# Peeling the first trip of every per-engine loop that started at index 0 and leaving out its start-up waits in the edge gather, running-max and layer-norm kernel

A Trainium2 kernel in raw Bass, reviewed for correctness before it was run.

## The reference

~~~python
import numpy as np
import jax
import jax.numpy as jnp
def _softmax(x, axis=-1):
    return jax.nn.softmax(x, axis=axis)
def _gelu(x):
    return jax.nn.gelu(x, approximate=True)
def _silu(x):
    return jax.nn.silu(x)
def _sigmoid(x):
    return jax.nn.sigmoid(x)
def _layernorm(x, axis=-1, eps=1e-05):
    m = jnp.mean(x, axis=axis, keepdims=True)
    v = jnp.var(x, axis=axis, keepdims=True)
    return (x - m) / jnp.sqrt(v + eps)
def _scatter_add(tgt, idx, src, axis=0):
    return tgt.at[idx].add(src)
def _segment_sum(src, seg, n):
    return jax.ops.segment_sum(src, seg, n)
kernel_name = 'mk_gnn_resnorm_d1_gnn_r8_14d9f1'
def setup_inputs(seed: int=0):
    np.random.seed(seed)
    _w = jnp.asarray
    def _rec_inputs():
        import jax
        import jax.numpy as jnp
        _gk = jax.random.key(seed)
        x = -0.0006008 + 1.001 * jax.random.normal(jax.random.fold_in(_gk, 1), (6250, 256), jnp.float32)
        src = jax.random.randint(jax.random.fold_in(_gk, 2), (100000,), 0, 6250, jnp.int32)
        dst = jax.random.randint(jax.random.fold_in(_gk, 3), (100000,), 0, 6250, jnp.int32)
        _o = jnp.argsort(dst, stable=True)
        src = src[_o]
        dst = dst[_o]
        return (x, src, dst)
    x, src, dst = _rec_inputs()
    def _L0_gnn_setup():
        import jax, jax.numpy as jnp
        import numpy as np
        N_NODES = 1250
        N_EDGES = 40000
        D = 256
        key = jax.random.key(seed)
        k1, k2, k3, k4, k5 = jax.random.split(key, 5)
        x = jax.random.normal(k1, (N_NODES, D), dtype=jnp.float32)
        src = jax.random.randint(k2, (N_EDGES,), 0, N_NODES, dtype=jnp.int32)
        dst = jax.random.randint(k3, (N_EDGES,), 0, N_NODES, dtype=jnp.int32)
        s = 1.0 / np.sqrt(D)
        theta_w = jax.random.uniform(k4, (D, D), jnp.float32, -s, s)
        theta_b = jnp.zeros((D,), jnp.float32)
        phi_w = jax.random.uniform(k5, (D, D), jnp.float32, -s, s)
        phi_b = jnp.zeros((D,), jnp.float32)
        return {'x': x, 'src': src, 'dst': dst, 'theta_w': theta_w, 'theta_b': theta_b, 'phi_w': phi_w, 'phi_b': phi_b}
    _L0_gnn_all = _L0_gnn_setup()
    _L0_gnn_in = {k: v for k, v in _L0_gnn_all.items() if k in ('theta_w', 'theta_b', 'phi_w', 'phi_b')}
    del _L0_gnn_all
    return {'x': x, 'src': src, 'dst': dst, 'L0_gnn_theta_w': _L0_gnn_in['theta_w'], 'L0_gnn_theta_b': _L0_gnn_in['theta_b'], 'L0_gnn_phi_w': _L0_gnn_in['phi_w'], 'L0_gnn_phi_b': _L0_gnn_in['phi_b']}
def reference(x, src, dst, L0_gnn_theta_w, L0_gnn_theta_b, L0_gnn_phi_w, L0_gnn_phi_b):
    import jax
    import jax.numpy as jnp
    def _L0_gnn_ref(x, src, dst, theta_w, theta_b, phi_w, phi_b):
        import jax, jax.numpy as jnp
        import numpy as np
        N_NODES = 1250
        N_EDGES = 40000
        D = 256
        x_src = x[src]
        x_dst = x[dst]
        theta_x = (x_dst - x_src) @ theta_w.T + theta_b
        phi_x = x_src @ phi_w.T + phi_b
        e = jax.nn.relu(theta_x + phi_x)
        out = jax.ops.segment_max(e, dst, num_segments=x.shape[0])
        return jnp.where(jnp.isfinite(out), out, 0.0)
    x = _layernorm(x + _L0_gnn_ref(x, src, dst, L0_gnn_theta_w, L0_gnn_theta_b, L0_gnn_phi_w, L0_gnn_phi_b), axis=-1)
    return x
_drawn_inputs = setup_inputs
def setup_inputs(seed=0):
    import zlib
    import numpy as np
    out = dict(_drawn_inputs(seed))
    spreads = {'L0_gnn_theta_b': (0.0, 0.1), 'L0_gnn_phi_b': (0.0, 0.1)}
    factors = {}
    for name, (base, spread) in spreads.items():
        noise = np.random.default_rng([zlib.crc32(name.encode()), seed]).standard_normal(out[name].shape)
        drawn = base * np.exp(spread * noise) if base else spread * noise
        out[name] = jnp.asarray(drawn.astype(out[name].dtype))
    for name, factor in factors.items():
        out[name] = (out[name] * factor).astype(out[name].dtype)
    return out
~~~

## The kernel before

This version passed the check below.

~~~python
from contextlib import ExitStack
import concourse.bass as bass
from concourse import mybir
P = 128
ALU = mybir.AluOpType
ACT = mybir.ActivationFunctionType
F32 = mybir.dt.float32
BF16 = mybir.dt.bfloat16
I32 = mybir.dt.int32
AX_X = mybir.AxisListType.X
FLT_MAX = 3.4028234663852886e38
EPS = 1e-5
XSLOTS = 7
GROUPS = (6, 6, 5)
OUT_HALF = 4
def build(nc, x, xt, src, dst, theta_t, phi_t, theta_b, phi_b, out):
    N, D = x.shape
    E = src.shape[0]
    NT = (N + P - 1) // P
    KC = D // P
    STEPS = (E + P - 1) // P
    U = sum(GROUPS)
    TURNS = STEPS // U
    FULL_P = E // STEPS
    REST = E - FULL_P * STEPS
    LOOP_A = min(TURNS, NT)
    assert STEPS % U == 0 and NT % XSLOTS == 0 and D % P == 0 and FULL_P == P - 1
    assert NT - LOOP_A <= XSLOTS and NT <= P
    CHUNKS = NT // XSLOTS
    START = [sum(GROUPS[:g]) for g in range(len(GROUPS))]
    ACC0 = (0, 6, 0)
    OUT_TURNS = (NT - 1) // (2 * OUT_HALF)
    assert OUT_TURNS * 2 * OUT_HALF == NT - 1
    LAST_ROWS = N - (NT - 1) * P
    HALF_STEPS = 5 * OUT_HALF + 1
    FAR = 1 << 20
    with ExitStack() as ctx:
        def sb(name, shape, dt=F32):
            return ctx.enter_context(nc.sbuf_tensor(name, shape, dt))
        def ps(name, shape):
            return ctx.enter_context(nc.psum_tensor(name, shape, F32))
        def sem(name):
            return ctx.enter_context(nc.semaphore(name))
        b_table = nc.dram_tensor("b_table", (NT * P, D), F32).ap()
        runmax = nc.dram_tensor("runmax", (P * STEPS, D), F32).ap()
        runmax_by_p = runmax.rearrange("(p k) d -> p k d", p=P)
        xt_sb = sb("xt_sb", [P, XSLOTS, KC, P])
        theta_sb = sb("theta_sb", [P, KC, D])
        diff_sb = sb("diff_sb", [P, KC, D])
        bias = sb("bias", [P, D])
        bias2 = sb("bias2", [P, D])
        x_sb = sb("x_sb", [P, NT, D])
        a_sb = sb("a_sb", [P, NT, D])
        rows = sb("rows", [P, U, D])
        hist = sb("hist", [P, U, D])
        idx = sb("idx", [P, STEPS + U], I32)
        stage = sb("stage", [P, U], I32)
        reset = sb("reset", [P, STEPS])
        hi = sb("hi", [P, STEPS], BF16)
        lo = sb("lo", [P, STEPS], BF16)
        hot_hi = sb("hot_hi", [P, U, NT], BF16)
        hot_lo = sb("hot_lo", [P, U, P], BF16)
        cols_i = sb("cols_i", [P, P], I32)
        part_i = sb("part_i", [P, 1], I32)
        cols = sb("cols", [P, P])
        cols_b = sb("cols_b", [P, P], BF16)
        part = sb("part", [P, 1])
        ident = sb("ident", [P, P])
        ones = sb("ones", [P, P])
        below = sb("below", [P, NT])
        zero_b = sb("zero_b", [P, P], BF16)
        small = sb("small", [P, 16])
        fix_row = sb("fix_row", [P, 1], I32)
        carry_on = sb("carry_on", [P, P])
        scanned = sb("scanned", [P, KC, P + 1])
        fix = sb("fix", [P, D])
        csum = sb("csum", [P, P])
        ends = sb("ends", [P, P])
        end_row = sb("end_row", [P, NT + 2 * OUT_HALF], I32)
        has = sb("has", [P, NT])
        end_stage = sb("end_stage", [P, 2, OUT_HALF], I32)
        stats = sb("stats", [P, 2 * OUT_HALF, 6])
        meanvar = sb("meanvar", [P, 2 * OUT_HALF, 2])
        sd = sb("sd", [P, 2 * OUT_HALF])
        eps = sb("eps", [P, 1])
        rstd = sb("rstd", [P, 2 * OUT_HALF])
        shift = sb("shift", [P, 2 * OUT_HALF])
        hist_flat = hist[:].rearrange("p u d -> p (u d)")
        dwin = hist_flat[:, 0:STEPS + 2].bitcast(I32)
        flag = hist_flat[:, 1000:1000 + STEPS]
        pos = hist_flat[:, 2000:2000 + STEPS]
        pos_i = hist_flat[:, 3000:3000 + STEPS].bitcast(I32)
        assert STEPS + 2 <= 1000 and (U - 1) * D >= 3000 + STEPS
        acc = ps("acc", [P, 12, D])
        ps_a = ps("ps_a", [P, 512])
        ps_h = ps("ps_h", [P, 512])
        def b_psum(j):
            return acc[:, 2 * j, :] if j < 6 else ps_a[:, 0:D]
        s_w = sem("weights_loaded")
        s_xt = [sem(f"xt_loaded{j}") for j in range(XSLOTS)]
        s_idx = sem("src_loaded")
        s_dst = sem("dst_loaded")
        s_bias = sem("bias_loaded")
        s_x = sem("x_loaded")
        s_iota = sem("iotas_made")
        s_diff = sem("diff_made")
        s_bmm = sem("b_tile_in_psum")
        s_bev = sem("b_tile_evacuated")
        s_bout = [sem(f"b_tile_written{j}") for j in range(XSLOTS)]
        s_prep = sem("prep_steps")
        s_pad = sem("pads_cleared")
        s_const = sem("constants_ready")
        s_cleared = sem("hist_psum_cleared")
        s_amm = sem("a_tile_in_psum")
        s_aev = sem("a_tile_evacuated")
        s_stage = [sem(f"indices_staged{g}") for g in range(len(GROUPS))]
        s_got = [sem(f"rows_gathered{g}") for g in range(len(GROUPS))]
        s_fold = sem("steps_folded")
        s_copied = [sem(f"maxima_copied{g}") for g in range(len(GROUPS))]
        s_hout = [sem(f"maxima_written{g}") for g in range(len(GROUPS))]
        s_hot = sem("one_hots_made")
        s_hotused = sem("one_hots_used")
        s_tail = sem("tail_steps")
        s_pe = sem("tail_products")
        s_fixin = sem("fix_rows_gathered")
        s_fixed = sem("fix_rows_ready")
        s_fixout = sem("fix_rows_written")
        s_ends = sem("end_rows_staged")
        s_end = [sem(f"end_rows_gathered{j}") for j in range(2 * OUT_HALF)]
        s_o = sem("output_steps")
        s_sd = sem("deviations_ready")
        s_scale = sem("scales_ready")
        s_norm = sem("tiles_normalised")
        s_out = [sem(f"output_written{h}") for h in range(2)]
        block = ctx.enter_context(nc.Block())
        @block.sync
        def _(sp):
            sp.dma_start(theta_sb[:], theta_t.rearrange("(c p) d -> p c d", p=P)).then_inc(s_w, 16)
            sp.dma_start(diff_sb[:], phi_t.rearrange("(c p) d -> p c d", p=P)).then_inc(s_w, 16)
            for j in range(XSLOTS):
                sp.dma_start(xt_sb[:, j], xt[j]).then_inc(s_xt[j], 16)
            with sp.Fori(1, CHUNKS) as c:
                for j in range(XSLOTS):
                    sp.wait_ge(s_bmm, c * XSLOTS - XSLOTS + j + 1)
                    sp.dma_start(xt_sb[:, j], xt[bass.ds(c * XSLOTS + j, 1)].rearrange("a p c n -> p (a c) n")
                                 ).then_inc(s_xt[j], 16)
            sp.wait_ge(s_pad, 1)
            full = x[0:(NT - 1) * P].rearrange("(t p) d -> p t d", p=P)
            sp.wait_ge(s_bmm, NT)
            sp.dma_start(x_sb[:, 0:NT - 1, :], full).then_inc(s_x, 16)
            sp.dma_start(x_sb[0:LAST_ROWS, NT - 1, :], x[(NT - 1) * P:N]).then_inc(s_x, 16)
            sp.wait_ge(s_amm, NT - LOOP_A)
            sp.dma_start(xt_sb[:, 0], xt[0]).then_inc(s_xt[0], 16)
            with sp.Fori(0, TURNS) as i:
                for g, n in enumerate(GROUPS):
                    sp.wait_ge(s_copied[g], i + 1)
                    sp.dma_start(runmax_by_p[:, bass.ds(i * U + START[g], n), :],
                                 hist[:, START[g]:START[g] + n, :]).then_inc(s_hout[g], 16)
                sp.wait_ge(s_amm, NT - LOOP_A + 1 + i)
                sp.dma_start(xt_sb[:, 0], xt[bass.ds(i + 1, 1)].rearrange("a p c n -> p (a c) n")
                             ).then_inc(s_xt[0], 16)
            out_tiles = out[0:(NT - 1) * P].rearrange("(t p) d -> p t d", p=P)
            with sp.Fori(0, OUT_TURNS) as c:
                for h in range(2):
                    sp.wait_ge(s_norm, c * 2 * OUT_HALF + (h + 1) * OUT_HALF)
                    sp.dma_start(out_tiles[:, bass.ds(c * 2 * OUT_HALF + h * OUT_HALF, OUT_HALF), :],
                                 hist[:, h * OUT_HALF:(h + 1) * OUT_HALF, :]).then_inc(s_out[h], 16)
            sp.wait_ge(s_norm, NT)
            sp.dma_start(out[(NT - 1) * P:N], hist[0:LAST_ROWS, 0, :]).then_inc(s_out[0], 16)
            sp.wait_ge(s_out[0], 16 * (OUT_TURNS + 1))
            sp.wait_ge(s_out[1], 16 * OUT_TURNS)
            sp.wait_ge(s_xt[0], 16 * (CHUNKS + TURNS + 1))
        @block.gpsimd
        def _(pool):
            nc.gpsimd.iota(cols_i[:], pattern=[[1, P]], base=0, channel_multiplier=0).then_inc(s_iota, 1)
            nc.gpsimd.iota(part_i[:], pattern=[[1, 1]], base=0, channel_multiplier=1).then_inc(s_iota, 1)
            nc.gpsimd.iota(pos_i, pattern=[[1, STEPS]], base=0, channel_multiplier=0).then_inc(s_iota, 1)
            for j in range(XSLOTS):
                pool.wait_ge(s_bout[j], 16 * CHUNKS)
            with pool.Fori(0, TURNS) as i:
                for g, n in enumerate(GROUPS):
                    pool.wait_ge(s_stage[g], i + 1)
                    pool.nop(nofuse=True)
                    for s in range(START[g], START[g] + n):
                        pool.indirect_dma_start(
                            out=rows[:, s, :], out_offset=None, in_=b_table,
                            in_offset=bass.IndirectOffsetOnAxis(ap=stage[:, s:s + 1], axis=0)
                        ).then_inc(s_got[g], 16)
            for g in range(len(GROUPS)):
                pool.wait_ge(s_hout[g], 16 * TURNS)
            pool.wait_ge(s_const, 1)
            pool.indirect_dma_start(
                out=fix[:], out_offset=None, in_=runmax,
                in_offset=bass.IndirectOffsetOnAxis(ap=fix_row[:], axis=0),
                bounds_check=E - 1, oob_is_err=False).then_inc(s_fixin, 16)
            pool.wait_ge(s_fixed, 1)
            pool.indirect_dma_start(
                out=runmax, out_offset=bass.IndirectOffsetOnAxis(ap=fix_row[:], axis=0), in_=fix[:],
                in_offset=None, bounds_check=E - 1, oob_is_err=False).then_inc(s_fixout, 16)
            pool.wait_ge(s_fixout, 16)
            def gather_ends(h, j):
                pool.indirect_dma_start(
                    out=rows[:, h * OUT_HALF + j, :], out_offset=None, in_=runmax,
                    in_offset=bass.IndirectOffsetOnAxis(ap=end_stage[:, h, j:j + 1], axis=0)
                ).then_inc(s_end[h * OUT_HALF + j], 16)
            with pool.Fori(0, OUT_TURNS) as c:
                for h in range(2):
                    pool.wait_ge(s_ends, 2 * c + h + 1)
                    pool.nop(nofuse=True)
                    for j in range(OUT_HALF):
                        gather_ends(h, j)
            pool.wait_ge(s_ends, 2 * OUT_TURNS + 1)
            gather_ends(0, 0)
        @block.scalar
        def _(act):
            act.wait_ge(s_pad, 1)
            act.dma_start(idx[0:FULL_P, 0:STEPS],
                          src[0:FULL_P * STEPS].rearrange("(p k) -> p k", k=STEPS)).then_inc(s_idx, 16)
            act.dma_start(idx[FULL_P:P, 0:REST],
                          src[FULL_P * STEPS:E].rearrange("(p k) -> p k", p=1)).then_inc(s_idx, 16)
            act.dma_start(dwin[0:FULL_P, 1:STEPS + 1],
                          dst[0:FULL_P * STEPS].rearrange("(p k) -> p k", k=STEPS)).then_inc(s_dst, 16)
            act.dma_start(dwin[FULL_P:P, 1:REST + 1],
                          dst[FULL_P * STEPS:E].rearrange("(p k) -> p k", p=1)).then_inc(s_dst, 16)
            ends_of_runs = dst[0:FULL_P * STEPS].rearrange("(p k) -> p k", k=STEPS)
            with nc.allow_non_contiguous_dma(reason="one number per partition"):
                act.dma_start(dwin[1:P, 0:1], ends_of_runs[:, STEPS - 1:STEPS]).then_inc(s_dst, 16)
                starts = dst[STEPS:FULL_P * STEPS].rearrange("(p k) -> p k", k=STEPS)
                act.dma_start(dwin[0:FULL_P - 1, STEPS + 1:STEPS + 2], starts[:, 0:1]).then_inc(s_dst, 16)
                act.dma_start(dwin[FULL_P - 1:FULL_P, STEPS + 1:STEPS + 2],
                              dst[FULL_P * STEPS:FULL_P * STEPS + 1].rearrange("(p k) -> p k", p=1)
                              ).then_inc(s_dst, 16)
            act.dma_start(bias[:], theta_b.rearrange("(a d) -> a d", a=1).broadcast_to([P, D])).then_inc(s_bias, 16)
            act.dma_start(bias2[:], phi_b.rearrange("(a d) -> a d", a=1).broadcast_to([P, D])).then_inc(s_bias, 16)
            with act.Fori(0, CHUNKS) as c:
                for j in range(XSLOTS):
                    act.wait_ge(s_bev, c * XSLOTS + j + 1)
                    act.dma_start(b_table[bass.ds((c * XSLOTS + j) * P, P), :],
                                  rows[:, j, :]).then_inc(s_bout[j], 16)
            act.wait_ge(s_const, 1)
            with act.Fori(0, TURNS) as i:
                for g, n in enumerate(GROUPS):
                    act.wait_ge(s_fold, i * U + START[g] + n)
                    act.wait_ge(s_hout[g], 16 * i)
                    nc.scalar.copy(hist[:, START[g]:START[g] + n - 1, :],
                                   acc[:, ACC0[g]:ACC0[g] + n - 1, :]).then_inc(s_copied[g], 1)
            for g in range(len(GROUPS)):
                act.wait_ge(s_hout[g], 16 * TURNS)
            def deviation(turn, first, tiles, steps):
                act.wait_ge(s_o, turn * HALF_STEPS + steps)
                these = slice(first, first + tiles)
                nc.scalar.activation(sd[:, these], meanvar[:, these, 1], ACT.Sqrt,
                                     bias=eps[:, 0:1]).then_inc(s_sd, 1)
            def normalise(j):
                nc.scalar.activation(hist[:, j, :], rows[:, j, :], ACT.Identity, scale=rstd[:, j:j + 1],
                                     bias=shift[:, j:j + 1]).then_inc(s_norm, 1)
            with act.Fori(0, OUT_TURNS) as c:
                for h in range(2):
                    deviation(2 * c + h, h * OUT_HALF, OUT_HALF, 5 * OUT_HALF)
                    act.wait_ge(s_scale, 2 * c + h + 1)
                    act.wait_ge(s_out[h], 16 * c)
                    for j in range(h * OUT_HALF, (h + 1) * OUT_HALF):
                        normalise(j)
            deviation(2 * OUT_TURNS, 0, 1, 5)
            act.wait_ge(s_scale, 2 * OUT_TURNS + 1)
            act.wait_ge(s_out[0], 16 * OUT_TURNS)
            normalise(0)
        @block.tensor
        def _(pe):
            pe.wait_ge(s_diff, 1)
            with pe.Fori(0, CHUNKS) as c:
                for j in range(XSLOTS):
                    pe.wait_ge(s_xt[j], 16 * c + 16)
                    if j == 0:
                        pe.wait_ge(s_bev, c * XSLOTS)
                    for k in range(KC):
                        mm = pe.matmul(b_psum(j), xt_sb[:, j, k, :], diff_sb[:, k, :],
                                       start=(k == 0), stop=(k == KC - 1))
                    mm.then_inc(s_bmm, 1)
            pe.wait_ge(s_bev, NT)
            for t in range(LOOP_A, NT):
                j = t % XSLOTS
                for k in range(KC):
                    mm = pe.matmul(acc[:, 6 + 2 * (t - LOOP_A), :], xt_sb[:, j, k, :], theta_sb[:, k, :],
                                   start=(k == 0), stop=(k == KC - 1))
                mm.then_inc(s_amm, 1)
            pe.wait_ge(s_const, 1)
            pe.matmul(ps_a[:, 0:P], ones[:], ends[:], start=True, stop=True).then_inc(s_pe, 1)
            pe.matmul(ps_h[0:NT, 0:P], zero_b[:, 0:NT], zero_b[:], start=True, stop=False,
                      skip_group_check=True)
            pe.wait_ge(s_cleared, 1)
            with pe.Fori(0, TURNS) as i:
                pe.wait_ge(s_xt[0], 16 * CHUNKS + 16 + 16 * i)
                pe.wait_ge(s_aev, NT - LOOP_A + i)
                for k in range(KC):
                    mm = pe.matmul(ps_a[:, 0:D], xt_sb[:, 0, k, :], theta_sb[:, k, :],
                                   start=(k == 0), stop=(k == KC - 1))
                mm.then_inc(s_amm, 1)
                pe.wait_ge(s_hot, i + 1)
                for s in range(U):
                    mm = pe.matmul(ps_h[0:NT, 0:P], hot_hi[:, s, :], hot_lo[:, s, :],
                                   start=False, stop=False, skip_group_check=True)
                mm.then_inc(s_hotused, 1)
            pe.matmul(ps_h[0:NT, 0:P], zero_b[:, 0:NT], zero_b[:], start=False, stop=True,
                      skip_group_check=True).then_inc(s_pe, 1)
            pe.wait_ge(s_copied[1], TURNS)
            pe.wait_ge(s_fold, STEPS)
            for k in range(KC):
                mm = pe.transpose(acc[:, 6 + k, 0:P], hist[:, U - 1, k * P:(k + 1) * P], ident[:])
            mm.then_inc(s_pe, 1)
            pe.wait_ge(s_tail, 1)
            pe.matmul(ps_a[0:NT, 0:1], below[0:NT, :], csum[0:NT, P - 1:P], start=True,
                      stop=True).then_inc(s_pe, 1)
            pe.wait_ge(s_tail, 1 + KC)
            for k in range(KC):
                mm = pe.transpose(acc[:, 8 + k, 0:P], scanned[:, k, 0:P], ident[:])
            mm.then_inc(s_pe, 1)
            pe.wait_ge(s_tail, 2 + KC)
            pe.transpose(ps_a[:, 0:NT], ends[0:NT, :], ident[0:NT, 0:NT]).then_inc(s_pe, 1)
            pe.wait_ge(s_tail, 3 + KC)
            pe.transpose(ps_h[:, 0:NT], cols[0:NT, :], ident[0:NT, 0:NT]).then_inc(s_pe, 1)
        @block.vector
        def _(dve):
            prep = [0]
            def then(ins):
                prep[0] += 1
                ins.then_inc(s_prep, 1)
                dve.wait_ge(s_prep, prep[0])
            nc.vector.memset(idx[:], 0)
            nc.vector.memset(x_sb[96:P, NT - 1, :], 0.0)
            nc.vector.memset(dwin, -1).then_inc(s_pad, 1)
            dve.wait_ge(s_w, 32)
            nc.vector.tensor_tensor(diff_sb[:], diff_sb[:], theta_sb[:], ALU.subtract).then_inc(s_diff, 1)
            with dve.Fori(0, CHUNKS) as c:
                for j in range(XSLOTS):
                    dve.wait_ge(s_bmm, c * XSLOTS + j + 1)
                    dve.wait_ge(s_bout[j], 16 * c)
                    nc.vector.tensor_copy(rows[:, j, :], b_psum(j)).then_inc(s_bev, 1)
            dve.wait_ge(s_idx, 32)
            for g, n in enumerate(GROUPS):
                nc.vector.tensor_copy(stage[:, START[g]:START[g] + n],
                                      idx[:, START[g]:START[g] + n]).then_inc(s_stage[g], 1)
            dve.wait_ge(s_bias, 32)
            then(nc.vector.tensor_tensor(bias[:], bias[:], bias2[:], ALU.add))
            for t in range(LOOP_A, NT):
                dve.wait_ge(s_amm, t - LOOP_A + 1)
                nc.vector.tensor_tensor(a_sb[:, t, :], acc[:, 6 + 2 * (t - LOOP_A), :], bias[:],
                                        ALU.add).then_inc(s_aev, 1)
            dve.wait_ge(s_iota, 3)
            nc.vector.tensor_copy(cols[:], cols_i[:])
            nc.vector.tensor_copy(cols_b[:], cols_i[:])
            nc.vector.tensor_copy(pos, pos_i)
            then(nc.vector.tensor_copy(part[:], part_i[:]))
            nc.vector.tensor_scalar(ident[:], cols[:], part[:, 0:1], None, ALU.is_equal)
            nc.vector.tensor_scalar(below[:], cols[:, 0:NT], part[:, 0:1], None, ALU.is_gt)
            nc.vector.memset(ones[:], 1.0)
            nc.vector.memset(zero_b[:], 0.0)
            nc.vector.memset(fix[:], 0.0)
            nc.vector.memset(eps[:], EPS)
            nc.vector.memset(end_row[:, NT:NT + 2 * OUT_HALF], 0)
            nc.vector.memset(scanned[:, :, 0:1], 0.0)
            nc.vector.memset(hist[:, U - 1, :], -FLT_MAX)
            dve.wait_ge(s_dst, 80)
            cur, before, after = dwin[:, 1:STEPS + 1], dwin[:, 0:STEPS], dwin[:, 2:STEPS + 2]
            then(nc.vector.tensor_tensor(flag, cur, before, ALU.not_equal))
            nc.vector.tensor_copy(small[:, 0:1], flag[:, 0:1])
            nc.vector.tensor_scalar(reset[:], flag, -2.0, 1.0, ALU.mult, ALU.add)
            then(nc.vector.tensor_reduce(small[:, 1:2], flag, AX_X, ALU.max))
            nc.vector.tensor_scalar(reset[:], reset[:], FLT_MAX, None, ALU.mult)
            then(nc.vector.tensor_tensor(flag, cur, after, ALU.not_equal))
            then(nc.vector.scalar_tensor_tensor(flag, flag, -4096.0, pos, ALU.mult, ALU.add))
            then(nc.vector.tensor_reduce(small[:, 2:3], flag, AX_X, ALU.min))
            then(nc.vector.scalar_tensor_tensor(small[:, 3:4], small[:, 2:3], 0.0, small[:, 0:1],
                                                ALU.is_ge, ALU.add))
            then(nc.vector.tensor_scalar(small[:, 3:4], small[:, 3:4], float(FAR), 4096.0, ALU.mult, ALU.add))
            then(nc.vector.scalar_tensor_tensor(small[:, 4:5], part[:], float(STEPS), small[:, 3:4],
                                                ALU.mult, ALU.add))
            then(nc.vector.tensor_tensor(small[:, 5:6], small[:, 4:5], small[:, 2:3], ALU.add))
            nc.vector.tensor_copy(fix_row[:], small[:, 5:6])
            then(nc.vector.tensor_scalar(pos_i, cur, 7, None, ALU.arith_shift_right))
            nc.vector.tensor_copy(hi[:], pos_i)
            then(nc.vector.tensor_scalar(pos.bitcast(I32), cur, 127, None, ALU.bitwise_and))
            nc.vector.tensor_copy(lo[:], pos.bitcast(I32))
            then(nc.vector.tensor_scalar(ends[:], ident[:], small[:, 1:2], None, ALU.mult))
            nc.vector.memset(small[:, 6:7], 0.0).then_inc(s_const, 1)
            dve.wait_ge(s_pe, 1)
            then(nc.vector.tensor_scalar(carry_on[:], ps_a[:, 0:P], -2.0, 1.0, ALU.mult, ALU.add))
            nc.vector.tensor_scalar(carry_on[:], carry_on[:], FLT_MAX, None, ALU.mult).then_inc(s_cleared, 1)
            with dve.Fori(0, TURNS) as i:
                for g, n in enumerate(GROUPS):
                    dve.wait_ge(s_got[g], i * (16 * n) + 16 * n)
                    if g == 0:
                        dve.wait_ge(s_copied[2], i)
                    elif g == 1:
                        dve.wait_ge(s_copied[1], i)
                    else:
                        dve.wait_ge(s_copied[0], i + 1)
                    for s in range(n):
                        k = START[g] + s
                        former = acc[:, ACC0[g] + s - 1, :] if s else hist[:, (k - 1) % U, :]
                        new = acc[:, ACC0[g] + s, :] if s < n - 1 else hist[:, k, :]
                        if s == n - 1:
                            dve.wait_ge(s_hout[g], 16 * i)
                        dve.wait_ge(s_fold, i * U + k)
                        nc.vector.scalar_tensor_tensor(
                            new, former, reset[:, bass.ds(i * U + k, 1)], rows[:, k, :],
                            ALU.min, ALU.max).then_inc(s_fold, 1)
                    dve.wait_ge(s_fold, i * U + START[g] + n)
                    nc.vector.tensor_copy(stage[:, START[g]:START[g] + n],
                                          idx[:, bass.ds(i * U + (U + START[g]), n)]).then_inc(s_stage[g], 1)
                dve.wait_ge(s_amm, NT - LOOP_A + 1 + i)
                nc.vector.tensor_tensor(a_sb[:, bass.ds(i, 1), :].rearrange("p a d -> p (a d)"), ps_a[:, 0:D],
                                        bias[:], ALU.add).then_inc(s_aev, 1)
                dve.wait_ge(s_hotused, i)
                nc.vector.tensor_tensor(hot_hi[:], cols_b[:, 0:NT].unsqueeze(1).broadcast_to([P, U, NT]),
                                        hi[:, bass.ds(i * U, U)].unsqueeze(2).broadcast_to([P, U, NT]),
                                        ALU.is_equal)
                nc.vector.tensor_tensor(hot_lo[:], cols_b[:].unsqueeze(1).broadcast_to([P, U, P]),
                                        lo[:, bass.ds(i * U, U)].unsqueeze(2).broadcast_to([P, U, P]),
                                        ALU.is_equal).then_inc(s_hot, 1)
            dve.wait_ge(s_pe, 2)
            nc.vector.tensor_tensor_scan(csum[0:NT, :], ones[0:NT, :], ps_h[0:NT, 0:P], 0.0, ALU.mult,
                                         ALU.add).then_inc(s_tail, 1)
            dve.wait_ge(s_pe, 3)
            for k in range(KC):
                nc.vector.tensor_tensor_scan(scanned[:, k, 1:P + 1], carry_on[:], acc[:, 6 + k, 0:P], -FLT_MAX,
                                             ALU.min, ALU.max).then_inc(s_tail, 1)
            dve.wait_ge(s_pe, 4)
            dve.wait_ge(s_tail, 1 + KC)
            then(nc.vector.tensor_scalar(small[0:NT, 7:8], ps_a[0:NT, 0:1], -1.0, None, ALU.add))
            nc.vector.tensor_scalar(ends[0:NT, :], csum[0:NT, :], small[0:NT, 7:8], 0.0, ALU.add,
                                    ALU.max).then_inc(s_tail, 1)
            nc.vector.tensor_copy(cols[0:NT, :], ps_h[0:NT, 0:P]).then_inc(s_tail, 1)
            dve.wait_ge(s_pe, 6)
            nc.vector.tensor_copy(end_row[:, 0:NT], ps_a[:, 0:NT])
            dve.wait_ge(s_pe, 7)
            then(nc.vector.tensor_scalar(has[:], ps_h[:, 0:NT], 0.5, 2.0, ALU.is_gt, ALU.mult))
            then(nc.vector.tensor_scalar(has[:], has[:], 1.0, FLT_MAX, ALU.subtract, ALU.mult))
            dve.wait_ge(s_fixin, 16)
            nc.vector.tensor_tensor(fix[:].rearrange("p (k f) -> p k f", k=KC),
                                    fix[:].rearrange("p (k f) -> p k f", k=KC), acc[:, 8:8 + KC, 0:P],
                                    ALU.max).then_inc(s_fixed, 1)
            def half(turn, first, tiles, tile, gathered):
                base = turn * HALF_STEPS
                def at(j):
                    return rows[:, first + j, :]
                n = 0
                for j in range(tiles):
                    t = tile(j)
                    dve.wait_ge(s_end[first + j], gathered)
                    nc.vector.scalar_tensor_tensor(at(j), at(j), has[:, t], a_sb_tile(t), ALU.min,
                                                   ALU.add).then_inc(s_o, 1)
                n += tiles
                for j in range(tiles):
                    dve.wait_ge(s_o, base + n - tiles + j + 1)
                    nc.vector.scalar_tensor_tensor(at(j), at(j), FLT_MAX, at(j), ALU.is_le,
                                                   ALU.mult).then_inc(s_o, 1)
                n += tiles
                for j in range(tiles):
                    dve.wait_ge(s_o, base + n - tiles + j + 1)
                    nc.vector.scalar_tensor_tensor(at(j), at(j), 0.0, x_sb_tile(tile(j)), ALU.max,
                                                   ALU.add).then_inc(s_o, 1)
                n += tiles
                for j in range(tiles):
                    dve.wait_ge(s_o, base + n - tiles + j + 1)
                    nc.vector.bn_stats(stats[:, first + j, :], at(j)).then_inc(s_o, 1)
                n += tiles
                for j in range(tiles):
                    dve.wait_ge(s_o, base + n - tiles + j + 1)
                    dve.nop(nofuse=True)
                    nc.vector.bn_aggr(meanvar[:, first + j, :], stats[:, first + j, :]).then_inc(s_o, 1)
                n += tiles
                these = slice(first, first + tiles)
                dve.wait_ge(s_sd, turn + 1)
                nc.vector.reciprocal(rstd[:, these], sd[:, these]).then_inc(s_o, 1)
                dve.wait_ge(s_o, base + n + 1)
                nc.vector.scalar_tensor_tensor(shift[:, these], meanvar[:, these, 0], -1.0, rstd[:, these],
                                               ALU.mult, ALU.mult).then_inc(s_scale, 1)
            def a_sb_tile(t):
                return a_sb[:, t, :].rearrange("p a d -> p (a d)")
            def x_sb_tile(t):
                return x_sb[:, t, :].rearrange("p a d -> p (a d)")
            for h in range(2):
                nc.vector.tensor_copy(end_stage[:, h, :],
                                      end_row[:, h * OUT_HALF:(h + 1) * OUT_HALF]).then_inc(s_ends, 1)
            dve.wait_ge(s_x, 32)
            with dve.Fori(0, OUT_TURNS) as c:
                for h in range(2):
                    half(2 * c + h, h * OUT_HALF, OUT_HALF,
                         lambda j: bass.ds(c * 2 * OUT_HALF + h * OUT_HALF + j, 1), 16 * c + 16)
                    dve.wait_ge(s_norm, c * 2 * OUT_HALF + (h + 1) * OUT_HALF)
                    nc.vector.tensor_copy(
                        end_stage[:, h, :], end_row[:, bass.ds(c * 2 * OUT_HALF + (2 + h) * OUT_HALF, OUT_HALF)]
                    ).then_inc(s_ends, 1)
            half(2 * OUT_TURNS, 0, 1, lambda j: bass.ds(NT - 1, 1), 16 * OUT_TURNS + 16)
_INS = ["x", "xt", "src", "dst", "theta_t", "phi_t", "theta_b", "phi_b"]
def kernel(x, src, dst, L0_gnn_theta_w, L0_gnn_theta_b, L0_gnn_phi_w, L0_gnn_phi_b):
    import numpy as np
    import concourse.bacc as bacc
    from concourse.bass_utils import run_bass_kernel_spmd
    x = np.asarray(x)
    n, d = x.shape
    tiles = (n + P - 1) // P
    padded = np.zeros((tiles * P, d), x.dtype)
    padded[:n] = x
    xt = padded.reshape(tiles, P, d // P, P).transpose(0, 3, 2, 1)
    arrays = {
        "x": x, "xt": xt, "src": np.asarray(src), "dst": np.asarray(dst),
        "theta_t": np.asarray(L0_gnn_theta_w).T, "phi_t": np.asarray(L0_gnn_phi_w).T,
        "theta_b": np.asarray(L0_gnn_theta_b), "phi_b": np.asarray(L0_gnn_phi_b),
    }
    nc = bacc.Bacc("TRN2", target_bir_lowering=False, num_devices=1)
    ins, args = {}, []
    for name in _INS:
        a = np.ascontiguousarray(arrays[name])
        ins[f"in_{name}"] = a
        args.append(nc.dram_tensor(f"in_{name}", a.shape, mybir.dt.from_np(a.dtype), kind="ExternalInput").ap())
    out = nc.dram_tensor("out", (n, d), F32, kind="ExternalOutput").ap()
    build(nc, *args, out)
    r = run_bass_kernel_spmd(nc, [ins], core_ids=[0])
    return r.results[0]["out"]
~~~

## The change

Each engine's hardware loop body that started at index 0 becomes a small Python function. It is called once with a plain index of 0 and then from a loop that starts at 1. In the first call, waits whose target would be zero are not emitted, since nothing earlier has to be waited for. The arithmetic, buffers and semaphore protocol stay as they were, and the first trip is built with constant addresses and wait values.

~~~diff
--- before.py
+++ after.py
@@ -150,22 +150,28 @@
             sp.dma_start(x_sb[:, 0:NT - 1, :], full).then_inc(s_x, 16)
             sp.dma_start(x_sb[0:LAST_ROWS, NT - 1, :], x[(NT - 1) * P:N]).then_inc(s_x, 16)
             sp.wait_ge(s_amm, NT - LOOP_A)
             sp.dma_start(xt_sb[:, 0], xt[0]).then_inc(s_xt[0], 16)
-            with sp.Fori(0, TURNS) as i:
+            def turn(i, first):
                 for g, n in enumerate(GROUPS):
                     sp.wait_ge(s_copied[g], i + 1)
                     sp.dma_start(runmax_by_p[:, bass.ds(i * U + START[g], n), :],
                                  hist[:, START[g]:START[g] + n, :]).then_inc(s_hout[g], 16)
                 sp.wait_ge(s_amm, NT - LOOP_A + 1 + i)
                 sp.dma_start(xt_sb[:, 0], xt[bass.ds(i + 1, 1)].rearrange("a p c n -> p (a c) n")
                              ).then_inc(s_xt[0], 16)
+            turn(0, True)
+            with sp.Fori(1, TURNS) as i:
+                turn(i, False)
             out_tiles = out[0:(NT - 1) * P].rearrange("(t p) d -> p t d", p=P)
-            with sp.Fori(0, OUT_TURNS) as c:
+            def out_turn(c, first):
                 for h in range(2):
                     sp.wait_ge(s_norm, c * 2 * OUT_HALF + (h + 1) * OUT_HALF)
                     sp.dma_start(out_tiles[:, bass.ds(c * 2 * OUT_HALF + h * OUT_HALF, OUT_HALF), :],
                                  hist[:, h * OUT_HALF:(h + 1) * OUT_HALF, :]).then_inc(s_out[h], 16)
+            out_turn(0, True)
+            with sp.Fori(1, OUT_TURNS) as c:
+                out_turn(c, False)
             sp.wait_ge(s_norm, NT)
             sp.dma_start(out[(NT - 1) * P:N], hist[0:LAST_ROWS, 0, :]).then_inc(s_out[0], 16)
             sp.wait_ge(s_out[0], 16 * (OUT_TURNS + 1))
             sp.wait_ge(s_out[1], 16 * OUT_TURNS)
@@ -176,17 +182,20 @@
             nc.gpsimd.iota(part_i[:], pattern=[[1, 1]], base=0, channel_multiplier=1).then_inc(s_iota, 1)
             nc.gpsimd.iota(pos_i, pattern=[[1, STEPS]], base=0, channel_multiplier=0).then_inc(s_iota, 1)
             for j in range(XSLOTS):
                 pool.wait_ge(s_bout[j], 16 * CHUNKS)
-            with pool.Fori(0, TURNS) as i:
+            def turn(i, first):
                 for g, n in enumerate(GROUPS):
                     pool.wait_ge(s_stage[g], i + 1)
                     pool.nop(nofuse=True)
                     for s in range(START[g], START[g] + n):
                         pool.indirect_dma_start(
                             out=rows[:, s, :], out_offset=None, in_=b_table,
                             in_offset=bass.IndirectOffsetOnAxis(ap=stage[:, s:s + 1], axis=0)
                         ).then_inc(s_got[g], 16)
+            turn(0, True)
+            with pool.Fori(1, TURNS) as i:
+                turn(i, False)
             for g in range(len(GROUPS)):
                 pool.wait_ge(s_hout[g], 16 * TURNS)
             pool.wait_ge(s_const, 1)
             pool.indirect_dma_start(
@@ -202,14 +211,17 @@
                 pool.indirect_dma_start(
                     out=rows[:, h * OUT_HALF + j, :], out_offset=None, in_=runmax,
                     in_offset=bass.IndirectOffsetOnAxis(ap=end_stage[:, h, j:j + 1], axis=0)
                 ).then_inc(s_end[h * OUT_HALF + j], 16)
-            with pool.Fori(0, OUT_TURNS) as c:
+            def out_turn(c, first):
                 for h in range(2):
                     pool.wait_ge(s_ends, 2 * c + h + 1)
                     pool.nop(nofuse=True)
                     for j in range(OUT_HALF):
                         gather_ends(h, j)
+            out_turn(0, True)
+            with pool.Fori(1, OUT_TURNS) as c:
+                out_turn(c, False)
             pool.wait_ge(s_ends, 2 * OUT_TURNS + 1)
             gather_ends(0, 0)
         @block.scalar
         def _(act):
@@ -231,20 +243,27 @@
                               dst[FULL_P * STEPS:FULL_P * STEPS + 1].rearrange("(p k) -> p k", p=1)
                               ).then_inc(s_dst, 16)
             act.dma_start(bias[:], theta_b.rearrange("(a d) -> a d", a=1).broadcast_to([P, D])).then_inc(s_bias, 16)
             act.dma_start(bias2[:], phi_b.rearrange("(a d) -> a d", a=1).broadcast_to([P, D])).then_inc(s_bias, 16)
-            with act.Fori(0, CHUNKS) as c:
+            def chunk(c, first):
                 for j in range(XSLOTS):
                     act.wait_ge(s_bev, c * XSLOTS + j + 1)
                     act.dma_start(b_table[bass.ds((c * XSLOTS + j) * P, P), :],
                                   rows[:, j, :]).then_inc(s_bout[j], 16)
+            chunk(0, True)
+            with act.Fori(1, CHUNKS) as c:
+                chunk(c, False)
             act.wait_ge(s_const, 1)
-            with act.Fori(0, TURNS) as i:
+            def turn(i, first):
                 for g, n in enumerate(GROUPS):
                     act.wait_ge(s_fold, i * U + START[g] + n)
-                    act.wait_ge(s_hout[g], 16 * i)
+                    if not first:
+                        act.wait_ge(s_hout[g], 16 * i)
                     nc.scalar.copy(hist[:, START[g]:START[g] + n - 1, :],
                                    acc[:, ACC0[g]:ACC0[g] + n - 1, :]).then_inc(s_copied[g], 1)
+            turn(0, True)
+            with act.Fori(1, TURNS) as i:
+                turn(i, False)
             for g in range(len(GROUPS)):
                 act.wait_ge(s_hout[g], 16 * TURNS)
             def deviation(turn, first, tiles, steps):
                 act.wait_ge(s_o, turn * HALF_STEPS + steps)
@@ -253,31 +272,38 @@
                                      bias=eps[:, 0:1]).then_inc(s_sd, 1)
             def normalise(j):
                 nc.scalar.activation(hist[:, j, :], rows[:, j, :], ACT.Identity, scale=rstd[:, j:j + 1],
                                      bias=shift[:, j:j + 1]).then_inc(s_norm, 1)
-            with act.Fori(0, OUT_TURNS) as c:
+            def out_turn(c, first):
                 for h in range(2):
                     deviation(2 * c + h, h * OUT_HALF, OUT_HALF, 5 * OUT_HALF)
                     act.wait_ge(s_scale, 2 * c + h + 1)
-                    act.wait_ge(s_out[h], 16 * c)
+                    if not first:
+                        act.wait_ge(s_out[h], 16 * c)
                     for j in range(h * OUT_HALF, (h + 1) * OUT_HALF):
                         normalise(j)
+            out_turn(0, True)
+            with act.Fori(1, OUT_TURNS) as c:
+                out_turn(c, False)
             deviation(2 * OUT_TURNS, 0, 1, 5)
             act.wait_ge(s_scale, 2 * OUT_TURNS + 1)
             act.wait_ge(s_out[0], 16 * OUT_TURNS)
             normalise(0)
         @block.tensor
         def _(pe):
             pe.wait_ge(s_diff, 1)
-            with pe.Fori(0, CHUNKS) as c:
+            def chunk(c, first):
                 for j in range(XSLOTS):
                     pe.wait_ge(s_xt[j], 16 * c + 16)
-                    if j == 0:
+                    if j == 0 and not first:
                         pe.wait_ge(s_bev, c * XSLOTS)
                     for k in range(KC):
                         mm = pe.matmul(b_psum(j), xt_sb[:, j, k, :], diff_sb[:, k, :],
                                        start=(k == 0), stop=(k == KC - 1))
                     mm.then_inc(s_bmm, 1)
+            chunk(0, True)
+            with pe.Fori(1, CHUNKS) as c:
+                chunk(c, False)
             pe.wait_ge(s_bev, NT)
             for t in range(LOOP_A, NT):
                 j = t % XSLOTS
                 for k in range(KC):
@@ -288,9 +314,9 @@
             pe.matmul(ps_a[:, 0:P], ones[:], ends[:], start=True, stop=True).then_inc(s_pe, 1)
             pe.matmul(ps_h[0:NT, 0:P], zero_b[:, 0:NT], zero_b[:], start=True, stop=False,
                       skip_group_check=True)
             pe.wait_ge(s_cleared, 1)
-            with pe.Fori(0, TURNS) as i:
+            def turn(i, first):
                 pe.wait_ge(s_xt[0], 16 * CHUNKS + 16 + 16 * i)
                 pe.wait_ge(s_aev, NT - LOOP_A + i)
                 for k in range(KC):
                     mm = pe.matmul(ps_a[:, 0:D], xt_sb[:, 0, k, :], theta_sb[:, k, :],
@@ -300,8 +326,11 @@
                 for s in range(U):
                     mm = pe.matmul(ps_h[0:NT, 0:P], hot_hi[:, s, :], hot_lo[:, s, :],
                                    start=False, stop=False, skip_group_check=True)
                 mm.then_inc(s_hotused, 1)
+            turn(0, True)
+            with pe.Fori(1, TURNS) as i:
+                turn(i, False)
             pe.matmul(ps_h[0:NT, 0:P], zero_b[:, 0:NT], zero_b[:], start=False, stop=True,
                       skip_group_check=True).then_inc(s_pe, 1)
             pe.wait_ge(s_copied[1], TURNS)
             pe.wait_ge(s_fold, STEPS)
@@ -330,13 +359,17 @@
             nc.vector.memset(x_sb[96:P, NT - 1, :], 0.0)
             nc.vector.memset(dwin, -1).then_inc(s_pad, 1)
             dve.wait_ge(s_w, 32)
             nc.vector.tensor_tensor(diff_sb[:], diff_sb[:], theta_sb[:], ALU.subtract).then_inc(s_diff, 1)
-            with dve.Fori(0, CHUNKS) as c:
+            def chunk(c, first):
                 for j in range(XSLOTS):
                     dve.wait_ge(s_bmm, c * XSLOTS + j + 1)
-                    dve.wait_ge(s_bout[j], 16 * c)
+                    if not first:
+                        dve.wait_ge(s_bout[j], 16 * c)
                     nc.vector.tensor_copy(rows[:, j, :], b_psum(j)).then_inc(s_bev, 1)
+            chunk(0, True)
+            with dve.Fori(1, CHUNKS) as c:
+                chunk(c, False)
             dve.wait_ge(s_idx, 32)
             for g, n in enumerate(GROUPS):
                 nc.vector.tensor_copy(stage[:, START[g]:START[g] + n],
                                       idx[:, START[g]:START[g] + n]).then_inc(s_stage[g], 1)
@@ -385,24 +418,28 @@
             nc.vector.memset(small[:, 6:7], 0.0).then_inc(s_const, 1)
             dve.wait_ge(s_pe, 1)
             then(nc.vector.tensor_scalar(carry_on[:], ps_a[:, 0:P], -2.0, 1.0, ALU.mult, ALU.add))
             nc.vector.tensor_scalar(carry_on[:], carry_on[:], FLT_MAX, None, ALU.mult).then_inc(s_cleared, 1)
-            with dve.Fori(0, TURNS) as i:
+            def turn(i, first):
                 for g, n in enumerate(GROUPS):
                     dve.wait_ge(s_got[g], i * (16 * n) + 16 * n)
                     if g == 0:
-                        dve.wait_ge(s_copied[2], i)
+                        if not first:
+                            dve.wait_ge(s_copied[2], i)
                     elif g == 1:
-                        dve.wait_ge(s_copied[1], i)
+                        if not first:
+                            dve.wait_ge(s_copied[1], i)
                     else:
                         dve.wait_ge(s_copied[0], i + 1)
                     for s in range(n):
                         k = START[g] + s
                         former = acc[:, ACC0[g] + s - 1, :] if s else hist[:, (k - 1) % U, :]
                         new = acc[:, ACC0[g] + s, :] if s < n - 1 else hist[:, k, :]
                         if s == n - 1:
-                            dve.wait_ge(s_hout[g], 16 * i)
-                        dve.wait_ge(s_fold, i * U + k)
+                            if not first:
+                                dve.wait_ge(s_hout[g], 16 * i)
+                        if not first or k:
+                            dve.wait_ge(s_fold, i * U + k)
                         nc.vector.scalar_tensor_tensor(
                             new, former, reset[:, bass.ds(i * U + k, 1)], rows[:, k, :],
                             ALU.min, ALU.max).then_inc(s_fold, 1)
                     dve.wait_ge(s_fold, i * U + START[g] + n)
@@ -410,15 +447,19 @@
                                           idx[:, bass.ds(i * U + (U + START[g]), n)]).then_inc(s_stage[g], 1)
                 dve.wait_ge(s_amm, NT - LOOP_A + 1 + i)
                 nc.vector.tensor_tensor(a_sb[:, bass.ds(i, 1), :].rearrange("p a d -> p (a d)"), ps_a[:, 0:D],
                                         bias[:], ALU.add).then_inc(s_aev, 1)
-                dve.wait_ge(s_hotused, i)
+                if not first:
+                    dve.wait_ge(s_hotused, i)
                 nc.vector.tensor_tensor(hot_hi[:], cols_b[:, 0:NT].unsqueeze(1).broadcast_to([P, U, NT]),
                                         hi[:, bass.ds(i * U, U)].unsqueeze(2).broadcast_to([P, U, NT]),
                                         ALU.is_equal)
                 nc.vector.tensor_tensor(hot_lo[:], cols_b[:].unsqueeze(1).broadcast_to([P, U, P]),
                                         lo[:, bass.ds(i * U, U)].unsqueeze(2).broadcast_to([P, U, P]),
                                         ALU.is_equal).then_inc(s_hot, 1)
+            turn(0, True)
+            with dve.Fori(1, TURNS) as i:
+                turn(i, False)
             dve.wait_ge(s_pe, 2)
             nc.vector.tensor_tensor_scan(csum[0:NT, :], ones[0:NT, :], ps_h[0:NT, 0:P], 0.0, ALU.mult,
                                          ALU.add).then_inc(s_tail, 1)
             dve.wait_ge(s_pe, 3)
@@ -483,16 +524,19 @@
             for h in range(2):
                 nc.vector.tensor_copy(end_stage[:, h, :],
                                       end_row[:, h * OUT_HALF:(h + 1) * OUT_HALF]).then_inc(s_ends, 1)
             dve.wait_ge(s_x, 32)
-            with dve.Fori(0, OUT_TURNS) as c:
+            def out_turn(c, first):
                 for h in range(2):
                     half(2 * c + h, h * OUT_HALF, OUT_HALF,
                          lambda j: bass.ds(c * 2 * OUT_HALF + h * OUT_HALF + j, 1), 16 * c + 16)
                     dve.wait_ge(s_norm, c * 2 * OUT_HALF + (h + 1) * OUT_HALF)
                     nc.vector.tensor_copy(
                         end_stage[:, h, :], end_row[:, bass.ds(c * 2 * OUT_HALF + (2 + h) * OUT_HALF, OUT_HALF)]
                     ).then_inc(s_ends, 1)
+            out_turn(0, True)
+            with dve.Fori(1, OUT_TURNS) as c:
+                out_turn(c, False)
             half(2 * OUT_TURNS, 0, 1, lambda j: bass.ds(NT - 1, 1), 16 * OUT_TURNS + 16)
 _INS = ["x", "xt", "src", "dst", "theta_t", "phi_t", "theta_b", "phi_b"]
 def kernel(x, src, dst, L0_gnn_theta_w, L0_gnn_theta_b, L0_gnn_phi_w, L0_gnn_phi_b):
     import numpy as np
~~~

## The check

The check is the build for the chip, then a run in the instruction-level simulator with its race detector on. The run must end, and the outputs must be finite and agree with the reference within bounds. The ways it can end:

A. it passes
B. a data race: two accesses to the same memory (SBUF, PSUM or DRAM) that nothing orders, a PSUM bank conflict among them
C. a semaphore race: a wait that different increments can meet, or an increment or clear that is not ordered with a wait and can change what the wait sees
D. deadlock or hang: instructions wait on each other for ever, whether the build finds the cycle, the simulator stops, or the run times out
E. NaN or inf turns up in an output or on the way
F. wrong values: finite, but they differ from the reference by more than the check allows
G. a read of memory that was never written or still holds another tile's data, or an access out of bounds
H. the build refuses the kernel: no space, an operand or instruction that the hardware rules do not allow, or a check of the builder such as low-precision accumulation
I. the chip stops the program with an error

## The review, before the run

Sizes: N=6250 gives NT=49. E=100000 gives STEPS=782, U=17 and TURNS=46. LOOP_A=46, so `NT - LOOP_A` is 3. CHUNKS=7 and OUT_TURNS=6.

**Trip counts.** Every peeled loop is `f(0, True)` followed by `Fori(1, X)`, so X trips run as before. Totals are unchanged:
- `s_bev` reaches 49 and `s_fold` 782.
- `s_hout[g]` reaches 16·46, which ACT and Pool await after their loops.
- `s_xt[0]` reaches 16·(7+46+1), the value SP awaits last.
- `s_norm` reaches 6·8+1=49.

No loop was left starting at 0, which would have run trip 0 twice.

**Dropped waits, each evaluated at index 0.**
- ACT `s_hout[g], 16 * i` and `s_out[h], 16 * c`: 0.
- PE `s_bev, c * XSLOTS`: 0.
- DVE `s_bout[j], 16 * c`, `s_copied[2], i`, `s_copied[1], i`, `s_hout[g], 16 * i` and `s_hotused, i`: 0.
- DVE `s_fold, i * U + k` is skipped only under `not first or k` being false, so only for k=0. For k=1..16 the fold chain still waits.

Waits that are nonzero on trip 0 are kept: `s_copied[0], i + 1`, `s_aev, NT - LOOP_A + i` (3), `s_amm, NT - LOOP_A + 1 + i` (4), `s_hot, i + 1`, and `s_got[g]` at 16n. A wait for at least 0 orders nothing, so no happens-before edge is lost. Leaving out these waits cannot add a deadlock.

**PSUM banks in trip 0.** `acc` packs two slots per bank. Group 0 folds into slots 0–4 (banks 0–2) and group 1 into 6–10 (banks 3–5). Group 2 returns to slots 0–3, still behind `s_copied[0] >= 1`. Trip 1's group 0 waits for `s_copied[2] >= 1` and its group 1 for `s_copied[1] >= 1`. The earlier `acc` matmuls were evacuated by DVE itself. PE's first write to `ps_a` in the turn follows `s_cleared`, which DVE raises after reading the carry product.

**SBUF reuse.**
- ACT's first copy into `hist` follows `s_const` and `s_fold`, so the aliased `dwin`, `flag` and `pos` are finished.
- The seed `hist[:, U - 1, :]` is memset long before, with later `then(...)` waits between.
- The output phase overwrites `hist[:, 0:8]` only after the retained `s_hout[g], 16 * TURNS` waits.
- `hot_hi` and `hot_lo` have no reader before trip 0.

**DMA semaphores shared over trips.** The constant-address first DMA and the register-addressed second stay ordered:
- `s_hout[g]`: SP's second store needs `s_copied[g] >= 2`, and ACT reaches that only after `s_hout[g] >= 16`.
- `s_bout[j]`: the second store needs `s_bev`, which DVE raises after `s_bout[j] >= 16`.
- `s_xt[0]`: each reload in a turn waits for `s_amm`, which PE raises after consuming the last load.
- `s_out[h]`, `s_end` and `s_got` follow the same pattern.

**Constant indices.** `bass.ds` with an int was already used in the passing version: `lambda j: bass.ds(NT - 1, 1)` feeds `has`, `a_sb` and `x_sb`. `half` and `deviation` already ran with plain ints. Bounds hold: the DRAM slice is `xt[1:2]`, and its size-1 axis in `a p c n -> p (a c) n` is the same shape as before. The look-ahead read of `idx` in trip 0 covers columns 17–33.

**Python scoping.** The parameter `turn` in `deviation` and `half` shadows the new function only locally. `mm` is set and used inside `chunk` and `turn`. The lambda in `out_turn` sees its own `c` and `h` and is used at once.

**Numerics.** Operations and their order are identical.

**Least trusted place.** It is the int `bass.ds` on DRAM views such as `runmax_by_p[:, bass.ds(...), :]` and `xt[bass.ds(i + 1, 1)].rearrange(...)`, plus constant waits now sitting directly before their instructions. Both have close precedents: static DRAM slices, and `pool.wait_ge(s_const, 1)` directly before an indirect DMA.

Chances: A 93%, B 2%, C 1%, D 1%, E 0.5%, F 0.5%, G 0.5%, H 1%, I 0.5%.

Forecast: A

## The result

The version passed the check.

## Which parts matter

Each of these was run through the same check:

- the change without its part at lines 235 to 264 (from `with act.Fori(0, CHUNKS) as c:`) of the kernel before: passed the check
- the change without its part at lines 414 to 495 (from `dve.wait_ge(s_hotused, i)`) of the kernel before: deadlocked ("DeadlockException: Deadlock detected! / simulate(): machine quiescent with 45 timeline(s) still parked — deadlock: /   core 0 I-143: parked on SemWait { wait: SyncWait { sync_type: semaphore, id: 136, ant_name: Some("maxima_copied0"), wait_mode: sem_ge_imm, wait_value: Some(1), wait_reg: None }, receive_overhead_ns: 0 }")

## Why

**Trip counts.** Each body runs once as `f(0, True)` and then from a loop that starts at 1. With `TURNS` = 46, folds still total 782 and `s_hout[g]` still reaches 16·46. Leaving one loop at `Fori(0, …)` after its peeled call would repeat trip 0 and break these counts (not run).

**The dropped waits.** Each omitted target is zero at index 0: `16 * i`, `16 * c`, `c * XSLOTS` or `i`. For the fold, `if not first or k:` omits only the wait at k = 0, where `i * U + k` is 0. Such a wait is met at once and orders nothing.

**Fold chain in trip 0.** For k = 1 to 16 `dve.wait_ge(s_fold, i * U + k)` is still emitted, so each step waits for the maximum it reads. A guard of plain `if not first:` would have removed all of them. The Trainium skill page "VectorE: DVE Perf Modes" says that one instruction following another on the Vector engine does not make a read-after-write safe (not run here).

**PSUM reuse in trip 0.** `ACC0 = (0, 6, 0)` makes group 2 write slots 0–3, which ACT copies out for group 0. The line `dve.wait_ge(s_copied[0], i + 1)` waits for 1 on the first trip and was kept. Dropping it with its two neighbours would leave ACT's copy unordered against group 2's folds (not run).

**The boundary between trip 0 and trip 1.** SP's second store needs `s_copied[g]` at 2. ACT gets there only after `act.wait_ge(s_hout[g], 16 * i)` with i = 1. `s_bout[j]` is closed in the same way by DVE's retained wait in later chunks.

**The runs with a part left out.** Lines 235 to 264 of the kernel before hold all three ACT loops. Restoring them whole passes, so ACT's peeled form and its original loop both satisfy the check while the other engines are peeled. ACT at least need not be peeled together with its partners.

The second run says something different. Lines 414 to 495 hold the `s_hotused` wait, the end of DVE's turn loop and the output loop. The line that opens the turn loop lies before that range, so it stays as `def turn(i, first):`. The calls `turn(0, True)` and `turn(i, False)` are left out, so the body is defined and never issued.

The order of code is then as follows. SP, after reloading `xt[0]`, stands in its first turn at `sp.wait_ge(s_copied[g], i + 1)` with g = 0. ACT, in its first turn, must pass `act.wait_ge(s_fold, i * U + START[g] + n)`, a target of 6, before the copy that raises `s_copied[0]`. DVE goes from the instruction that raises `s_cleared` straight to `dve.wait_ge(s_pe, 2)`. PE's second increment of `s_pe` lies behind its turns, and the first of those waits for `s_hot`.

So SP waits for ACT, ACT for folds that nobody issues, DVE for PE, and PE for one-hots that nobody makes. The printed wait, `maxima_copied0` with immediate 1, fits SP, since DVE's own wait on that semaphore is in the body that was not issued.

**Not settled.** This deadlock comes from the missing calls and does not show whether the `s_hotused` guard matters. No run keeps the zero waits inside the peeled calls, drops a nonzero one, or restores the PE, SP or Pool loops alone. No time is shown, so a gain in speed is open.

## On a chip

The pass leaves open whether the kernel runs right on a chip and whether the peeled trips save any time, since no chip run or timing is shown. The code keeps its bank order through waits such as `dve.wait_ge(s_copied[0], i + 1)`. The skill page on PSUM says that two engines accessing one bank and quadrant at the same time raise a collision error on hardware and that colliding reads can return wrong data.

## The review in hindsight

The forecast was right. The deciding step was evaluating each omitted target at index 0 and then listing the waits that are nonzero there: "Waits that are nonzero on trip 0 are kept". Reading the k = 0 condition separately from the other guards mattered, because that one drops a single wait out of a chain of seventeen.

The second deciding step was counting trips for every peeled loop: "No loop was left starting at 0". The run that lost DVE's calls shows how much hangs on that count, since DVE, issuing none of its turns, left the others waiting.

One closure was by analogy. For `bass.ds` with an int on DRAM views the review cited "static DRAM slices" and int `bass.ds` on SBUF tiles, neither of which is the same call. It rightly named this as the least trusted place, and the pass now shows that the build accepts it.

## What to carry to other kernels

When a loop's first trip is peeled, evaluate every wait at index 0: a target of zero can go, while a target that is nonzero there, such as `i + 1` or one with a constant offset, stays unless another wait or an explicit drain is shown to give the same order. Check on every engine that is peeled that the body is both called for trip 0 and looped from 1, because a body that is defined but never called can leave the other engines parked, as the second run shows. Peeling some engines while another keeps its loop passed here, in the run with ACT's loops restored; elsewhere, check that the increments and the nonzero waits over all trips are unchanged.
